# A change to a kernel

A Trainium2 kernel in raw Bass. Each change is traced through the code before it is run; then its result is given, and at the end why.

## The inputs

From the reference program:

~~~python
kernel_name = 'mk_xattn_seq_d4_seqx_r8_b01fb3'
~~~

The reference program's inputs, by name, type and shape:

~~~text
x: float32 [8, 256, 256]
ctx_2048: float32 [8, 64, 256]
mask_BxS2_bf1: bool [8, 64]
mask_Bx1xSxS2_ff0: float32 [8, 1, 256, 64]
L0_xattn_Wq: float32 [256, 256]
L0_xattn_Wk: float32 [256, 256]
L0_xattn_Wv: float32 [256, 256]
L0_xattn_Wo: float32 [256, 256]
L0_xattn_ln_gamma: float32 [256]
L0_xattn_ln_beta: float32 [256]
L0_xattn_gate: float32 [1]
L1_xattn_Wq: float32 [256, 256]
L1_xattn_bq: float32 [256]
L1_xattn_Wk: float32 [256, 64]
L1_xattn_bk: float32 [64]
L1_xattn_Wv: float32 [256, 64]
L1_xattn_bv: float32 [64]
L1_xattn_Wo: float32 [256, 256]
L1_xattn_bo: float32 [256]
L1_xattn_gamma: float32 [256]
L1_xattn_beta: float32 [256]
L2_xattn_ln1_w: float32 [256]
L2_xattn_ln1_b: float32 [256]
L2_xattn_q_w: float32 [256, 256]
L2_xattn_q_b: float32 [256]
L2_xattn_k_w: float32 [256, 256]
L2_xattn_k_b: float32 [256]
L2_xattn_v_w: float32 [256, 256]
L2_xattn_v_b: float32 [256]
L2_xattn_cproj_w: float32 [256, 256]
L2_xattn_cproj_b: float32 [256]
L2_xattn_ln2_w: float32 [256]
L2_xattn_ln2_b: float32 [256]
L2_xattn_fc_w: float32 [256, 1024]
L2_xattn_fc_b: float32 [1024]
L2_xattn_proj_w: float32 [1024, 256]
L2_xattn_proj_b: float32 [256]
L3_xattn_ln1_scale: float32 [256]
L3_xattn_ln1_offset: float32 [256]
L3_xattn_wq1: float32 [256, 2048]
L3_xattn_bq1: float32 [2048]
L3_xattn_wk1: float32 [256, 2048]
L3_xattn_bk1: float32 [2048]
L3_xattn_wv1: float32 [256, 2048]
L3_xattn_bv1: float32 [2048]
L3_xattn_wo1: float32 [2048, 256]
L3_xattn_bo1: float32 [256]
L3_xattn_bias_k1: float32 [1, 1, 16, 128]
L3_xattn_bias_v1: float32 [1, 1, 16, 128]
L3_xattn_ln2_scale: float32 [256]
L3_xattn_ln2_offset: float32 [256]
L3_xattn_wq2: float32 [256, 2048]
L3_xattn_bq2: float32 [2048]
L3_xattn_wk2: float32 [256, 2048]
L3_xattn_bk2: float32 [2048]
L3_xattn_wv2: float32 [256, 2048]
L3_xattn_bv2: float32 [2048]
L3_xattn_wo2: float32 [2048, 256]
L3_xattn_bo2: float32 [256]
L3_xattn_bias_k2: float32 [1, 1, 16, 128]
L3_xattn_bias_v2: float32 [1, 1, 16, 128]
L3_xattn_ln_mlp_scale: float32 [256]
L3_xattn_ln_mlp_offset: float32 [256]
L3_xattn_w_fc1: float32 [256, 1024]
L3_xattn_b_fc1: float32 [1024]
L3_xattn_w_fc2: float32 [1024, 256]
L3_xattn_b_fc2: float32 [256]
~~~

## The kernel

This version passes the check below. Parts that the changes do not touch are left out, as marked.

~~~python
from contextlib import ExitStack
import concourse.bass as bass
from concourse import mybir
F32 = mybir.dt.float32
F32R = mybir.dt.float32r
BF16 = mybir.dt.bfloat16
U8 = mybir.dt.uint8
ALU = mybir.AluOpType
ACT = mybir.ActivationFunctionType
X = mybir.AxisListType.X
P = 128
D = 256
DC = D // P
B, T, S = 8, 256, 64
TT = T // P
# ... lines 16 to 22 left out
BANK = 512
# ... lines 24 to 43 left out
NU = len(UNITS)
# ... lines 45 to 59 left out
        self.engine, self.known = engine, {}
    def wait_ge(self, sem, value):
        if self.known.get(sem.name, 0) < value:
            self.known[sem.name] = value
            self.engine.wait_ge(sem, value)
# ... lines 65 to 78 left out
def build(nc, A, out):
    with ExitStack() as ctx:
        def sb(name, shape, dt=F32):
            return ctx.enter_context(nc.sbuf_tensor(name, shape, dt))
        def sem(name):
            return ctx.enter_context(nc.semaphore(name))
        sc = [ctx.enter_context(nc.psum_tensor(f"scores{i}", [P, GS], F32)) for i in range(2)]
        work = [ctx.enter_context(nc.psum_tensor(f"work{i}", [P, BANK], F32)) for i in range(4)]
# ... lines 87 to 217 left out
        def xb(b):
            return x[:, TT * b:TT * (b + 1), :]
# ... lines 220 to 229 left out
        s_out = sem("s_out")
        pe_ctx, pe_key, pe_v, pe_x, pe_q = (sem(f"pe_{n}") for n in ("ctx", "key", "v", "x", "q"))
        pe_sc, pe_pT, pe_av, pe_rT, pe_wo, pe_bo = (sem(f"pe_{n}") for n in ("sc", "pT", "av", "rT", "wo", "bo"))
        pe_mx, pe_f1, pe_f2, pe_bias = (sem(f"pe_{n}") for n in ("mx", "f1", "f2", "bias"))
# ... lines 234 to 245 left out
        d_mT, d_mr, d_lT, d_bias = (sem(f"d_{n}") for n in ("mT", "mr", "lT", "bias"))
# ... lines 247 to 251 left out
        p_const, p_rstd, p_kd, p_half, p_sum, p_spr = (sem(f"p_{n}") for n in ("const", "rstd", "kd", "half", "sum", "spr"))
        p_xb, p_mul, p_l1, p_xm, p_xl, p_pr = (sem(f"p_{n}") for n in ("xb", "mul", "l1", "xm", "xl", "pr"))
# ... lines 254 to 262 left out
        order += [("m3", b) for b in range(B)]
        LN = {what: i for i, what in enumerate(order)}
        def ends_on_act(what):
            return what[0] in ("l1", "l2", "in") or what in (("m3", 0), ("m3", 1))
# ... lines 267 to 293 left out
        def step_banks(j):
            return [work[0], work[1], work[2], work[3]] if j % 2 == 0 else [work[2], work[3], work[0], work[1]]
        def key_bank(i):
            return fbank[i] if i < 4 else step_banks(i - 4)[0]
        def places_of_quarters():
            places, used_until = {}, [-4 * PAIRS] * N_PLACES
            for i in range(8 * PAIRS):
                n, g = divmod(i, 4)
                both = sorted(sorted(range(N_PLACES), key=lambda k: used_until[k])[:2])
                assert max(used_until[k] for k in both) <= i - 4
                places[n, g] = *both, max(0, *(used_until[k] + 1 for k in both))
                for bb, k in enumerate(both):
                    used_until[k] = 4 * n + 2 * bb + 1
            return places
        PLACES = places_of_quarters()
        def both_keys(i, c, part):
            first, second, _ = PLACES[divmod(i, 4)]
            a, b = place_at[first] + part, place_at[second] + part
            return all_keys[:, a:b + 1:b - a, c, :].rearrange("p b (h k) -> p b h k", h=4)
        def both_values(i, q, part):
            first, second, _ = PLACES[divmod(i, 4)]
            a, b = value_at[first] + part, value_at[second] + part
            return all_values[:, a:b + 1:b - a, q, :]
        def attention_of(i):
            n, g = divmod(i, 4)
            return 1 + n // PAIRS, n, g
        def spread_done(u):
            n = sum(1 for w in range(u + 1) if w + 1 < NU and UNITS[w + 1][0] == 1)
            return (a_spr, n) if u + 1 < NU and UNITS[u + 1][0] == 1 else (p_spr, u + 1 - n)
        def in_pairs(u):
            return u > 0 and UNITS[u - 1][0] != 1 and (u == NU or UNITS[u][0] != 1)
        def reciprocals_bank(u):
# ... lines 326 to 331 stand in the diff
            return range(FIRST[u - 1] + LAYERS[UNITS[u - 1][0]]["tiles"] // 2, FIRST[u]) if 0 < u <= NU else range(0)
        def sync(e):
            e = Waits(e)
            def load(name, dst, src):
                nc.sync.dma_start(dst, src).then_inc(s_in[name], 16)
            ctx_tiles = A["ctx"].rearrange("(n p) d -> p n d", p=P)
            load("ctx0", ctx_raw[:, 0:1, :], ctx_tiles[:, 0:1, :])
            load("cols", cols[:, :], A["cols"])
            load("ident", ident[:, :], A["ident"])
            load("l0_wk", w_small["l0_wk"], A["l0_wk"])
            load("l0_wq", w_small["l0_wq"], A["l0_wq"])
            load("xT0", xT[:, 0, :, :], A["xT"][:, 0, :, :])
            load("ctx", ctx_raw[:, 1:, :], ctx_tiles[:, 1:, :])
            load("head16", head_of_row[16], A["head16"])
            load("mask", mask_u8[0:1, :], A["mask"])
            load("mask", mask_u8[S:S + 1, :], A["mask"])
            load("l0_wv", w_small["l0_wv"], A["l0_wv"])
            load("half", half_of_row, A["half"])
            load("xT1", xT[:, 1, :, :], A["xT"][:, 1, :, :])
            load("xT2", xT[:, 2:, :, :], A["xT"][:, 2:, :, :])
            load("l0_wo", w_small["l0_wo"], A["l0_wo"])
            load("x", x[:, :, :], A["x"].rearrange("(n p) d -> p n d", p=P))
            load("head8", head_of_row[8], A["head8"])
            load("ctxT", ctxT[:, :, :], A["ctxT"])
            load("rows_early", rows_early, A["rows"][0:ROWS_EARLY, :].unsqueeze(0).broadcast_to([P, ROWS_EARLY, D]))
            load("rows_late", rows_late[:, :, :],
                 A["rows"][ROWS_EARLY:, :].unsqueeze(0).broadcast_to([P, len(ROWS) - ROWS_EARLY, D]))
            load("mask_tok", mask_tok, A["mask_tok"].rearrange("(n p) s -> p n s", p=P))
            for i in (1, 2):
                for k in "kvqo":
                    load(f"l{i}_w{k}", w_small[f"l{i}_w{k}"], A[f"l{i}_w{k}"])
# ... lines 363 to 375 left out
            e.wait_ge(d_res, NU)
            load("ln_rows", ln_rows, A["ln_rows"].rearrange("(k a) d -> k a d", k=2).unsqueeze(0).broadcast_to([P, 2, 2, D]))
            for g in range(4):
                if g < 2:
                    load_quarter("k", g)
                load_w3(1, g, "qo")
            e.wait_ge(pe_f1, 4 * B)
            for i in range(2):
                load_quarter("v", i)
            last = 4 * (PAIRS - 1)
            for i in range(2, 8 * PAIRS + 2):
                if i < 8 * PAIRS:
                    e.wait_ge(pe_kp, i - 1)
                    load_quarter("k", i)
                if i >= 4:
                    e.wait_ge(pe_vp, i - 3)
                    load_quarter("v", i - 2)
                if i in (5, 7, 9, 11):
                    q = (i - 5) // 2
                    e.wait_ge(d_wt, H3)
                    if q > 0:
                        e.wait_ge(d_vs, H3 + 4 * q)
                    load("l3_wo_sums", wq_products, A["l3_wo2"].rearrange("p (h d) -> p h d", h=H3)[:, 4 * q:4 * q + 4, :])
                g = i - 2 - last
                if 0 <= g < 4:
                    e.wait_ge(pe_pk, 2 * (last + g) + 2)
                    load_w3(2, g, "q")
                if 2 <= g < 6:
                    e.wait_ge(pe_pv, 2 * (last + g - 2) + 2)
                    load_w3(2, g - 2, "o")
            e.wait_ge(pe_pk, 2 * 8 * PAIRS)
# ... lines 407 to 416 stand in the diff
            def transposes(bank, src):
                for t in range(TT):
                    for c in range(DC):
                        last = tr(bank[:, c * T + t * P:c * T + (t + 1) * P], src[:, t, c * P:(c + 1) * P], ident[:, :])
                return last
            def context(c, bank):
                for n in range(1, CN):
                    last = tr(bank[:, n * P:(n + 1) * P], ctx_norm[:, n, c * P:(c + 1) * P], ident[:, :])
                last.then_inc(pe_ctx, 1)
            def first_context():
                e.wait_ge(s_in["ident"], 16)
                e.wait_ge(*NORMS["ctx0"])
                for c in range(DC):
                    last = tr(work[0][:, c * P:(c + 1) * P], ctx_norm[:, 0, c * P:(c + 1) * P], ident[:, :])
                last.then_inc(pe_ctx0, 1)
            def first_keys():
                e.wait_ge(s_in["l0_wk"], 16)
                e.wait_ge(d_aT0, 2)
                for o in range(DC):
                    for c in range(DC):
                        last = mm(work[2][:, o * P:(o + 1) * P], w_small["l0_wk"][:, c, o * P:(o + 1) * P], aT[:, c, 0:P],
                                  start=(c == 0), stop=(c == DC - 1))
                last.then_inc(pe_key0, 1)
            def keys(layer, o, bank):
                L = LAYERS[layer]
                e.wait_ge(s_in[f"l{layer}_wk"], 16)
                if layer == 0:
                    e.wait_ge(d_aT, 2)
                    e.wait_ge(a_vd, 2)
                    e.wait_ge(a_qT, 2)
                else:
# ... lines 448 to 453 left out
            def output_bias(layer):
# ... lines 455 to 457 left out
                for c in range(DC):
                    last = mm(work[2][:, 0:D], col(f"l{layer}_bv", c).broadcast_to([P, P]), w_small[f"l{layer}_wo"][:, c, :],
                              start=(c == 0), stop=(c == DC - 1))
                last.then_inc(pe_bo, 1)
            def values(u):
# ... lines 463 to 466 left out
                bank = work[2] if u == 1 else work[3]
# ... lines 468 to 485 left out
            def source(u):
# ... lines 487 to 491 left out
                if layer == 1:
                    e.wait_ge(d_res, u - B + 1)
                    src = xb(b)
# ... lines 495 to 497 left out
                transposes(work[2], src).then_inc(pe_x, 1)
            def queries(u):
# ... lines 500 to 512 left out
                for o in range(DC):
                    for c in range(DC):
                        last = mm(work[3][:, o * T:(o + 1) * T], w[:, c, o * P:(o + 1) * P], src[:, c, :],
# ... lines 516 to 557 left out
            def probs_transposed(k):
# ... lines 559 to 564 left out
                for half in range(2):
                    e.wait_ge(a_pT, 2 * (k - 1) + half + 1)
                    for q in range(4):
                        last = tr(work[half][:, q * P:(q + 1) * P], probs[k % 4][:, (4 * half + q) * P:(4 * half + q + 1) * P],
# ... lines 569 to 582 left out
            def weighted(u):
# ... lines 584 to 593 left out
                for g in range(LAYERS[layer]["tiles"] // 2):
                    pT = probsT[group_of(FIRST[u] + 2 * g) % 3]
                    for i in range(2):
                        for r in range(4):
                            q = 2 * r + i if layer == 1 else 4 * i + r
                            c = g if layer == 1 else i
                            last = mm(work[2][32 * r:32 * r + 32, c * T:(c + 1) * T], vd[:, 8 * g + q, :], pT[:, q, :, :],
                                      start=(layer != 1 or i == 0), stop=(layer != 1 or i == 1), skip_group_check=True)
                    last.then_inc(pe_av, 1)
            def output(u):
# ... lines 604 to 607 left out
                if layer == 1:
                    e.wait_ge(d_part, 9)
                    e.wait_ge(p_const, 6)
                    mm(work[2][:, :], ones_bf[0:96, :], bias_parts[0:96, :].unsqueeze(1).broadcast_to([96, TT, D]),
                       start=True, stop=False, skip_group_check=True)
                for t in range(TT):
                    for c in range(DC):
                        last = mm(work[2][:, t * D:(t + 1) * D], oT_bufs[u % 2][:, c, t * P:(t + 1) * P], w[:, c, :],
                                  start=(layer != 1 and c == 0), stop=(c == DC - 1), skip_group_check=True)
                last.then_inc(pe_wo, 1)
            def next_layer(u):
                if u + 3 < NU and UNITS[u + 3][1] == 0:
                    layer = UNITS[u + 3][0]
                    e.wait_ge(d_res, u - 1)
                    keys(layer, 0, work[2])
# ... lines 623 to 626 left out
                    keys(layer, 1, work[3])
                    output_bias(layer)
            def products(bank, stationary, moving, start, stop):
                (s_hi, s_lo), (m_hi, m_lo) = stationary, moving
                mm(bank, s_hi, m_hi, start=start, stop=False)
                mm(bank, s_hi, m_lo, start=False, stop=False)
                return mm(bank, s_lo, m_hi, start=False, stop=stop)
            def mlp_source(b):
                e.wait_ge(*NORMS["m2", b])
                if b == 0:
                    e.wait_ge(a_qT, NU)
                elif b == 2:
                    e.wait_ge(d_res, NU)
                elif b == 1:
                    e.wait_ge(d_mT, 2)
                else:
                    e.wait_ge(d_mT, 2 * (b - 2) + 2)
                transposes(mlp_bank(b), norm[(B + b) % 3]).then_inc(pe_mx, 1)
            def hidden(b, f):
# ... lines 646 to 653 left out
                for j in range(2):
                    for c in range(DC):
                        last = products(fbank[f][:, j * T:(j + 1) * T],
# ... lines 657 to 659 left out
            def projected(b):
# ... lines 661 to 667 left out
                else:
                    e.wait_ge(d_mr, b - 1)
                for t in range(TT):
                    for f in range(FC):
                        last = products(work[b % 2][:, t * D:(t + 1) * D],
                                        [v[:, f, t * P:(t + 1) * P] for v in m2_hid[b % 2]],
                                        [w[:, f, :] for w in m2_w2], f == 0, f == FC - 1)
                last.then_inc(pe_f2, 1)
# ... lines 676 to 678 left out
            for u in range(NU + 1):
# ... lines 680 to 709 left out
                    queries(u + 1)
                    weighted(u - 1)
                    reciprocals_transposed(u - 1)
                else:
                    for k in late:
                        probs_transposed(k)
                    if u == 0:
                        e.wait_ge(*NORMS["ctx"])
                        for c in range(DC):
                            context(c, work[c])
                    elif u == 1:
                        keys(0, 0, work[2])
                    if tiles:
                        both_scores(u, 1)
                    next_layer(u)
                    if u == 0:
                        values(0)
                        values(1)
                    elif u == 1:
                        keys(0, 1, work[3])
                    if B <= u + 2 < NU:
                        source(u + 2)
                    if u == NU:
                        hidden(0, 0)
                    if u > 0:
                        reciprocals_transposed(u - 1)
                        if u + 1 < NU:
                            values(u + 1)
                        weighted(u - 1)
                    if u == NU:
                        hidden(0, 1)
# ... lines 741 to 750 stand in the diff
            hidden(0, 3)
            for b in range(1, B):
                hidden(b, 0)
                hidden(b, 1)
                if b + 1 < B:
                    mlp_source(b + 1)
                hidden(b, 2)
                projected(b - 1)
                hidden(b, 3)
            def project(w, i, bank):
                a, n, g = attention_of(i)
                p = n % PAIRS
                for h in range(4):
                    for c in range(DC):
                        last = mm(bank[:, h * P:(h + 1) * P], w[:, c, h * K3:(h + 1) * K3],
                                  ctxT[:, c, p * P:(p + 1) * P], start=(c == 0), stop=(c == DC - 1))
                return last
            def first_free(j):
                e.wait_ge(d_mr, B)
                e.wait_ge(d_kl, 2 * keys_before(j))
                e.wait_ge(d_vl, 2 * values_before(j) - 1)
                e.wait_ge(d_lr, tiles_before(j - 1))
            def second_free(j):
                e.wait_ge(d_mr, B)
                e.wait_ge(d_kl, 2 * keys_before(j))
                e.wait_ge(d_vl, 2 * values_before(j))
                e.wait_ge(d_lT, inputs_before(j - 1))
            def third_free(j):
                if j > -4:
                    e.wait_ge(d_mr, B)
                e.wait_ge(a_lk, keys_before(j))
                e.wait_ge(d_lr, tiles_before(j))
            def fourth_free(j):
                if j > -4:
                    e.wait_ge(d_mr, B)
# ... lines 786 to 803 left out
            def tile_scores(j):
# ... lines 805 to 812 left out
                for g in range(4):
                    k = place_at[PLACES[n, g][bb]]
                    for c in range(DC):
                        last = products(sc[j % 2][:, g * QUARTER:(g + 1) * QUARTER],
# ... lines 817 to 867 left out
            def tile_output(j):
                n, bb = j // 4, j // 2 % 2
                for q in range(GH // 2):
# ... lines 871 to 873 left out
                    last = products(step_banks(j + 1)[0][:, 0:D], [v[:, q, :] for v in pT_l3],
# ... lines 875 to 888 left out
            def last_source(b):
                bank = work[2 + b % 2]
                e.wait_ge(*NORMS["m3", b])
                if b >= 2:
                    e.wait_ge(d_mT, 2 * (B + b - 2) + 2)
                    e.wait_ge(d_lr, 4 * B - 1)
                elif b == 0:
                    third_free(4 * B - 2)
                else:
                    e.wait_ge(d_tl, 8 * B - 2)
                transposes(bank, fixed[2 + b % 2]).then_inc(pe_mx, 1)
            def last_hidden(b, f):
                e.wait_ge(a_sh, B + b + 1)
                e.wait_ge(d_sl, B + b + 1)
                e.wait_ge(a_wh, 8 + 4)
                e.wait_ge(p_wl, 4)
                if b > 0:
                    e.wait_ge(a_g, 4 * (B + b - 1) + f + 1)
                else:
                    e.wait_ge(d_lsub, 4 * B - 1 + f // 2)
                for j in range(2):
                    for c in range(DC):
                        last = products(fbank[f][:, j * T:(j + 1) * T],
                                        [w[:, c, (2 * f + j) * P:(2 * f + j + 1) * P] for w in w1_parts],
                                        [v[:, c, :] for v in src_parts[b % 2]], c == 0, c == DC - 1)
                last.then_inc(pe_f1, 1)
            def last_projected(b):
                e.wait_ge(a_hh, 4 * (B + b) + 4)
                e.wait_ge(d_hl, 4 * (B + b) + 4)
                e.wait_ge(a_wh, 16)
                e.wait_ge(p_wl, 8)
                if b < 2:
                    e.wait_ge(d_tl, 8 * B)
                    e.wait_ge(d_vl, 16 * PAIRS)
                    e.wait_ge(d_lr, 4 * B)
                else:
# ... lines 925 to 934 stand in the diff
            for j in STEPS:
                key, value, i = key_of(j), value_of(j), input_of(j)
                if key is not None and key >= 2:
                    key_projection(j, key)
                if value is not None:
                    value_projection(j, value)
                if tile_of(j) is not None and j < 4 * B - 1:
                    tile_scores(j)
                if key is not None:
                    key_products(j, key)
                if j == 4 * B - 2:
                    last_source(0)
                elif j == 4 * B - 1:
                    last_hidden(0, 0)
                elif j == 4 * B:
                    last_hidden(0, 2)
                    last_source(1)
                if tile_of(j - 1) is not None:
                    tile_transposed(j - 1)
                if j == 4 * B - 2:
                    tile_scores(j + 1)
                elif j == 4 * B - 1:
                    last_hidden(0, 1)
                elif j == 4 * B:
                    last_hidden(0, 3)
                if value is not None:
                    value_products(j, value)
                if tile_of(j - 1) is not None:
                    tile_output(j - 1)
                if i is not None:
                    tile_source(j, i)
                if j in (-1, 15):
                    value_constants(j, 1 if j < 0 else 2)
            for b in range(1, B):
                last_hidden(b, 0)
                last_hidden(b, 1)
# ... lines 971 to 980 stand in the diff
            e = Waits(e)
            v = nc.vector
            bn = agg = 0
            def ln_stats(what, src, tiles):
                nonlocal bn, agg
                st = stat[LN[what] % 4]
                before = order[LN[what] - 4] if LN[what] >= 4 else None
                if before in NORMS and NORMS[before][0] is a_norm:
                    e.wait_ge(*NORMS[before])
                for t in range(tiles):
                    v.bn_stats(st[:, 12 * t:12 * t + 6], src[:, t, :]).then_inc(d_bn, 1)
                for t in range(tiles):
                    bn, agg = bn + 1, agg + 1
                    e.wait_ge(d_bn, bn)
                    v.bn_aggr(st[:, 12 * t + 6:12 * t + 8], st[:, 12 * t:12 * t + 6]).then_inc(d_agg, 1)
            def ln_finish(what, src, dst, tiles):
                st = stat[LN[what] % 4]
                e.wait_ge(p_rstd, LN[what] + 1)
                for t in range(tiles):
                    last = v.tensor_scalar(dst[:, t, :], src[:, t, :], st[:, 12 * t + 6:12 * t + 7],
                                           st[:, 12 * t + 9:12 * t + 10], ALU.subtract, ALU.mult)
                last.then_inc(d_norm, 1)
            def affine(bank, dst, gamma, beta, done):
                for c in range(DC):
                    v.tensor_scalar(dst[:, c, :], bank[:, c * T:(c + 1) * T], col(gamma, c), col(beta, c), ALU.mult,
                                    ALU.add).then_inc(done, 1)
            e.wait_ge(s_in["ctx0"], 16)
            ln_stats("ctx0", ctx_raw, 1)
            ln_finish("ctx0", ctx_raw, ctx_norm, 1)
            e.wait_ge(s_in["cols"], 16)
            e.wait_ge(pe_ctx0, 1)
            for c in range(DC):
                v.tensor_scalar(aT[:, c, 0:P], work[0][:, c * P:(c + 1) * P], col("l0_g", c), col("l0_b", c), ALU.mult,
                                ALU.add).then_inc(d_aT0, 1)
# ... lines 1015 to 1018 left out
            for i, row_of in enumerate((slice(0, 1), slice(S, S + 1))):
                v.tensor_scalar(mask_row["l2"][row_of, :], mask_u8[row_of, :], -1.0, -LOWEST, ALU.add,
# ... lines 1021 to 1026 left out
            for c in range(DC):
                e.wait_ge(pe_ctx, c + 1)
                v.tensor_scalar(aT[:, c, P:], work[c][:, P:], col("l0_g", c), col("l0_b", c), ALU.mult,
                                ALU.add).then_inc(d_aT, 1)
            def tile_max(k, g, t):
# ... lines 1032 to 1039 left out
                if layer == 1:
# ... lines 1041 to 1047 left out
                    last = v.scalar_tensor_tensor(out=masked, in0=s3, scalar=LAYERS[1]["scale"], in1=msk, op0=ALU.mult,
                                                  op1=ALU.add)
# ... lines 1050 to 1074 left out
            def tile_sums(k):
# ... lines 1076 to 1083 left out
                v.tensor_reduce(sums[u % 2][:, k - FIRST[u], :], src, X, ALU.add).then_inc(d_ts, 1)
# ... lines 1085 to 1090 left out
            def unit_normal(u):
# ... lines 1092 to 1094 left out
                v.tensor_tensor(flat(oT_bufs[u % 2]), work[2][:, :], recT_bufs[u % 2], ALU.mult).then_inc(d_o, 1)
            def unit_residual(u):
                layer, b = UNITS[u]
                y3 = work[2][:, :].rearrange("p (t d) -> p t d", t=TT)
                e.wait_ge(pe_wo, u + 1)
                if layer == 0:
                    e.wait_ge(a_gate, 1)
                    e.wait_ge(s_in["x"], 16)
                    v.scalar_tensor_tensor(out=xb(b), in0=y3, scalar=tanh_gate[:, 0:1], in1=xb(b), op0=ALU.mult,
                                           op1=ALU.add).then_inc(d_res, 1)
                else:
                    if layer == 2:
                        e.wait_ge(p_xb, b + 1)
                    v.tensor_tensor(xb(b), y3, xb(b), ALU.add).then_inc(d_res, 1)
            def output_bias(layer):
                e.wait_ge(pe_bo, layer)
                e.wait_ge(s_in["rows_early"], 16)
                v.tensor_tensor(row(f"l{layer}_bo"), work[2][:, 0:D], row(f"l{layer}_bo"), ALU.add).then_inc(d_bo, 1)
# ... lines 1113 to 1132 left out
            def mlp_stats(b):
                e.wait_ge(d_res, 2 * B + b + 1)
                ln_stats(("m2", b), xb(b), TT)
            def mlp_norm(b):
# ... lines 1137 to 1140 left out
                ln_finish(("m2", b), xb(b), norm[(B + b) % 3], TT)
# ... lines 1142 to 1171 left out
            for u in range(NU + 2):
# ... lines 1173 to 1176 left out
                if len(tiles) == 4:
# ... lines 1178 to 1180 left out
                    if ended[0] == 1:
                        e.wait_ge(d_res, u - 1)
                        ln_stats(("l1", ended[1]), xb(ended[1]), TT)
# ... lines 1184 to 1190 left out
                    if coming[0] == 2:
                        b = coming[1]
                        e.wait_ge(p_l1, b + 1)
                        ln_stats(("l2", b), xb(b), TT)
# ... lines 1195 to 1214 left out
                if ended[0] == 1:
                    e.wait_ge(d_res, u - 1)
                    ln_stats(("l1", ended[1]), xb(ended[1]), TT)
# ... lines 1218 to 1232 left out
                if coming[0] == 2:
                    b = coming[1]
                    e.wait_ge(p_l1, b + 1)
                    ln_stats(("l2", b), xb(b), TT)
# ... lines 1237 to 1263 left out
            def mlp_residual(i):
                b = i % B
                e.wait_ge(pe_f2, i + 1)
                e.wait_ge(p_xm, i + 1)
                v.tensor_tensor(xb(b), work[b % 2][:, :].rearrange("p (t d) -> p t d", t=TT), xb(b),
                                ALU.add).then_inc(d_mr, 1)
            def wq_sums(a, g):
# ... lines 1271 to 1278 left out
                for h in range(4):
                    v.tensor_tensor_reduce(wq_products[:, h, :], w3_wq[:, 4 * g + h, :], ln_rows[:, 1, a - 1, :], 1.0 / D,
                                           col(f"l3_bq{a}", 4 * g + h), ALU.mult, ALU.add,
                                           wq_bias[n % 2][:, h:h + 1]).then_inc(d_wt, 1)
            def wq_biased(a, g):
# ... lines 1284 to 1286 left out
                v.tensor_tensor(w, w, wq_bias[n % 2].unsqueeze(2).broadcast_to([P, 4, D]), ALU.add).then_inc(d_wq, 1)
            def value_sums(a, q):
# ... lines 1289 to 1293 left out
                for h in range(4 * q, 4 * q + 4):
# ... lines 1295 to 1300 left out
                    else:
                        e.wait_ge(d_vs, n)
                        v.scalar_tensor_tensor(value_sum, w, col(f"l3_vb{a}", h), value_sum, ALU.mult,
                                               ALU.add).then_inc(d_vs, 1)
# ... lines 1305 to 1309 left out
            for b in range(B):
# ... lines 1311 to 1326 left out
                if b > 0:
                    mlp_residual(b - 1)
                mlp_hidden_low(b, 3)
            def tile_norm(i):
                b = i % B
                if i < B:
                    e.wait_ge(d_mr, b + 1)
                else:
                    e.wait_ge(d_lr, 2 * b + 2)
                ln_stats(("in", i), xb(b), TT)
# ... lines 1337 to 1340 left out
            mlp_residual(B - 1)
            def tile_source(i):
# ... lines 1343 to 1349 left out
                v.tensor_scalar(high, bank, 1.0, None, ALU.add).then_inc(d_lh, 1)
                e.wait_ge(d_lh, i + 1)
                v.scalar_tensor_tensor(out=low, in0=bank, scalar=1.0, in1=high.bitcast(F32), op0=ALU.add,
# ... lines 1353 to 1385 left out
            def tile_sums(j):
# ... lines 1387 to 1392 left out
                v.tensor_reduce(den, e3, X, ALU.add).then_inc(d_sum, 1)
                e.wait_ge(d_sum, j + 1)
                v.tensor_tensor(den, den, pr[:, GS:GS + H3], ALU.add).then_inc(d_den, 1)
                e.wait_ge(d_den, j + 1)
                v.reciprocal(r, den).then_inc(d_lrec, 1)
            def tile_residual(j):
# ... lines 1399 to 1401 left out
                v.tensor_tensor(xb(b)[:, t, :], step_banks(j + 1)[0][:, 0:D], xb(b)[:, t, :],
                                ALU.add).then_inc(d_lr, 1)
            def value_constants(j, a):
                e.wait_ge(pe_bias, a)
                e.wait_ge(s_in["rows_late"], 16)
                v.tensor_tensor(row(f"l3_bo{a}"), step_banks(j)[1][:, 0:D], row(f"l3_bo{a}"),
                                ALU.add).then_inc(d_bias, 1)
            def last_norm(b):
                e.wait_ge(d_lr, 4 * B // 2 + 2 * b + 2)
                if b >= 2:
                    e.wait_ge(pe_mx, B + b - 1)
                ln_stats(("m3", b), xb(b), TT)
            def last_normal(b):
                ln_finish(("m3", b), xb(b), fixed[2 + b % 2], TT)
            def last_affine(b):
                e.wait_ge(pe_mx, B + b + 1)
                if b < 2:
                    e.wait_ge(pe_ls, 2 * (2 * B - 2 + b) + 2)
                else:
                    e.wait_ge(a_sh, B + b - 1)
                affine(work[2 + b % 2], fixed[b % 2], "l3_gm", "l3_bm", d_mT)
            def last_low(b):
                e.wait_ge(a_sh, B + b + 1)
                e.wait_ge(d_mT, 2 * (B + b) + 2)
                v.tensor_tensor(src_parts[b % 2][1], fixed[b % 2], src_parts[b % 2][0].bitcast(F32),
                                ALU.subtract).then_inc(d_sl, 1)
            def hidden_low(b, f):
                e.wait_ge(a_hh, 4 * (B + b) + f + 1)
                hi, lo = (p[:, 2 * f:2 * f + 2, :] for p in hid_parts[b % 2])
                v.tensor_tensor(lo, hid_whole[f], hi.bitcast(F32), ALU.subtract).then_inc(d_hl, 1)
            for j in STEPS:
                i = input_of(j)
                ahead = (j + 4) // 2 if j % 2 == 0 and 0 <= j < 4 * B - 4 else None
                if tile_of(j) is not None:
                    tile_max_over(j)
                if j == -4:
                    for key in range(2):
                        key_low(key)
                elif j > -3 and key_of(j) is not None:
                    key_low(key_of(j))
                if j == 4 * B - 1:
# ... lines 1443 to 1448 stand in the diff
                    tile_low(j - 1)
                if j == 4 * B:
                    hidden_low(0, 1)
                if tile_of(j) is not None and j < 4 * B - 1:
                    tile_shifted(j)
                if j == 4 * B - 2:
                    last_affine(0)
                if value_of(j) is not None:
                    value_low(value_of(j))
                if j == -4:
                    value_sums(1, 3)
                if j in (1, 3, 5, 7):
                    value_sums(2, j // 2)
                if 11 <= j < 15:
                    wq_biased(2, j - 11)
                if 10 <= j < 14:
                    wq_sums(2, j - 10)
                if ahead is not None:
                    tile_norm(ahead)
                if tile_of(j) is not None:
                    tile_sums(j)
                if j == 4 * B - 2:
                    last_low(0)
                if j == 4 * B:
                    last_low(1)
                if tile_of(j - 1) is not None and j != 4 * B - 2:
                    tile_residual(j - 1)
                if i is not None:
                    tile_source(i)
                if j in (-1, 15):
                    value_constants(j, 1 if j < 0 else 2)
                if j in (4 * B - 4, 4 * B - 3):
                    last_norm(j - 4 * B + 4)
            for b in range(B):
                if b > 0:
                    hidden_low(b, 0)
                    if b + 1 < B:
                        last_affine(b + 1)
                    hidden_low(b, 1)
                    if b + 1 < B:
# ... lines 1489 to 1500 stand in the diff
            def unit_source(u):
                dst = srcT[u % 3]
                e.wait_ge(pe_x, u - B + 1)
                if u >= B + 3:
                    e.wait_ge(pe_q, u - 2)
                if UNITS[u][0] < 2:
                    last = act(dst, work[2][:, :].rearrange("p (c t) -> p c t", c=DC), ACT.Copy)
                else:
                    for c in range(DC):
                        last = act(dst[:, c, :], work[2][:, c * T:(c + 1) * T], ACT.Identity, bias=col("l2_b1", c),
                                   scale=col("l2_g1", c))
                last.then_inc(a_sT, 1)
            def unit_queries(u):
                bq = LAYERS[UNITS[u][0]]["bq"]
                dst = qT_bufs[u % 3]
                e.wait_ge(pe_q, u + 1)
                if u >= 3:
                    e.wait_ge(pe_sc, FIRST[u - 2])
                if bq is None:
                    last = act(dst, work[3][:, :].rearrange("p (c t) -> p c t", c=DC), ACT.Copy)
                else:
                    for c in range(DC):
                        last = act(dst[:, c, :], work[3][:, c * T:(c + 1) * T], ACT.Identity, bias=col(bq, c))
                last.then_inc(a_qT, 1)
            def unit_keys(layer, o, bank):
                bk = LAYERS[layer]["bk"]
                n = slice(P if layer == 0 else 0, CTX)
                dst = kT_small[layer % 2][:, o, n]
                e.wait_ge(pe_key, 2 * layer + o + 1)
                if layer == 2:
                    e.wait_ge(p_kd, B)
# ... lines 1532 to 1535 left out
            def unit_values(u):
# ... lines 1537 to 1544 left out
                bank = work[2] if u == 1 else work[3]
                for h in range(2):
                    if layer == 1:
                        src = work[3][:, 0:D].rearrange("p (q e h m) -> p q e h m", e=2, h=2, m=8)[:, :, :, h, :]
# ... lines 1549 to 1579 left out
            def probs_out(k):
                pT, t = probsT[group_of(k) % 3], k % 2
                for half in range(2):
                    e.wait_ge(pe_pT, 2 * k + half + 1)
                    e.wait_ge(pe_av, group_of(k) - 2)
                    act(pT[:, 4 * half:4 * half + 4, t, :], work[half][:, :].rearrange("p (q n) -> p q n", n=P),
# ... lines 1586 to 1615 left out
            def next_layer(u):
                if u + 3 < NU and UNITS[u + 3][1] == 0:
                    for o in range(DC):
                        unit_keys(UNITS[u + 3][0], o, work[2 + o])
# ... lines 1620 to 1622 left out
            act(kT_small[0][:, :, 0:P], work[2][:, 0:DC * P].rearrange("p (o n) -> p o n", n=P), ACT.Copy).then_inc(a_key0, 1)
            unit_queries(0)
            unit_values(0)
            for u in range(NU + 1):
# ... lines 1627 to 1629 left out
                if len(tiles) == 4:
# ... lines 1631 to 1646 left out
                    if ended[0] == 1:
                        ln_finish(("l1", ended[1]), xb(ended[1]), xb(ended[1]))
                    if coming[0] == 2:
# ... lines 1650 to 1652 left out
                        ln_finish(("l2", b), xb(b), norm[b % 3])
# ... lines 1654 to 1665 left out
                else:
# ... lines 1667 to 1669 left out
                    if u == 1:
                        for o in range(DC):
                            unit_keys(0, o, work[2 + o])
# ... lines 1673 to 1692 left out
                if ended[0] == 1:
                    ln_finish(("l1", ended[1]), xb(ended[1]), xb(ended[1]))
                if u + 2 < NU and UNITS[u + 2][0] == 1:
                    key_diagonal(u + 2)
                if coming[0] == 2:
# ... lines 1698 to 1700 left out
                    ln_finish(("l2", b), xb(b), norm[b % 3])
# ... lines 1702 to 1704 left out
            def mlp_hidden(b, f):
# ... lines 1706 to 1719 left out
                if b >= 2:
                    e.wait_ge(pe_f2, b - 1)
# ... lines 1722 to 1738 left out
            def key_products(i):
                e.wait_ge(pe_f2, B)
# ... lines 1741 to 1754 left out
            def value_products(i):
                e.wait_ge(d_mr, B)
# ... lines 1757 to 1761 left out
            def tile_norm(i):
# ... lines 1763 to 1766 left out
                ln_finish(("in", i), xb(i % B), fixed[2 + i % 2])
            def last_norm(b):
                e.wait_ge(pe_lx, 2 * B - 1 + b)
                ln_finish(("m3", b), xb(b), fixed[2 + b % 2])
# ... lines 1771 to 1796 left out
            def last_hidden(b, f):
# ... lines 1798 to 1808 left out
                if b >= 2:
                    e.wait_ge(pe_f2, B + b - 1)
# ... lines 1811 to 1816 left out
            for j in STEPS:
# ... lines 1818 to 1832 left out
                if j == 4 * B - 2:
                    last_norm(1)
# ... lines 1835 to 1843 left out
                if j == 4 * B - 3:
                    last_norm(0)
# ... lines 1846 to 1857 left out
        def gpsimd(e):
            e = Waits(e)
            g = nc.gpsimd
            def rstd(what, tiles):
                per_tile = stat[LN[what] % 4][:, 0:12 * tiles].rearrange("p (t k) -> p t k", k=12)
                e.wait_ge(d_agg, AGGREGATES[what])
                g.tensor_scalar(per_tile[:, :, 8], per_tile[:, :, 7], 1e-6 if what[0] == "l1" else 1e-5, None,
                                ALU.add).then_inc(p_var, 1)
                e.wait_ge(p_var, VARIANCES[what])
                g.tensor_tensor(per_tile[:, :, 9], per_tile[:, :, 8], minus_half[:, 0:tiles], ALU.pow).then_inc(p_rstd, 1)
                if ends_on_act(what):
                    g.tensor_scalar(per_tile[:, :, 11], per_tile[:, :, 6], -1.0, None, ALU.mult).then_inc(p_var, 1)
                    e.wait_ge(p_var, VARIANCES[what] + 1)
                    e.wait_ge(p_rstd, LN[what] + 1)
                    g.tensor_tensor(per_tile[:, :, 10], per_tile[:, :, 11], per_tile[:, :, 9], ALU.mult).then_inc(p_shift, 1)
# ... lines 1873 to 1895 left out
            def tile_sums(k):
# ... lines 1897 to 1900 left out
                g.tensor_tensor(halves, e3[:, :, 0:n], e3[:, :, n:S], ALU.add).then_inc(p_half, 1)
                e.wait_ge(p_half, quartered(k + 1))
                e.wait_ge(d_ts, k - 1)
                g.tensor_tensor(quarters[k % 2], halves[:, :, 0:n // 2], halves[:, :, n // 2:n], ALU.add).then_inc(p_sum, 1)
# ... lines 1905 to 1909 left out
            def add_row(b, name, done):
                g.tensor_tensor(xb(b), xb(b), row(name).unsqueeze(1).broadcast_to([P, TT, D]), ALU.add).then_inc(done, 1)
# ... lines 1912 to 1916 left out
            def norm_affine(b):
                e.wait_ge(*NORMS["l1", b])
                g.tensor_tensor(xb(b), xb(b), row("l1_g").unsqueeze(1).broadcast_to([P, TT, D]), ALU.mult).then_inc(p_mul, 1)
                e.wait_ge(p_mul, b + 1)
                add_row(b, "l1_b", p_l1)
            def mlp_bias(b):
                e.wait_ge(*NORMS["m2", b])
                e.wait_ge(s_in["rows_late"], 16)
                add_row(b, "l2_pb", p_xm)
# ... lines 1926 to 1932 left out
            rstd("ctx0", 1)
            rstd("ctx", CN - 1)
            key_diagonal(0)
            key_diagonal(1)
            for u in range(NU + 2):
# ... lines 1938 to 1945 left out
                if len(tiles) == 4:
                    if ended[0] == 1:
                        rstd(("l1", ended[1]), TT)
# ... lines 1949 to 1951 left out
                    if coming[0] == 2:
                        rstd(("l2", coming[1]), TT)
# ... lines 1954 to 1968 left out
                if ended[0] == 1:
                    rstd(("l1", ended[1]), TT)
                if u == 2 * B:
                    rstd(("l2", coming[1]), TT)
                if NU - 3 <= u < NU - 1:
                    rstd(("m2", u - NU + 3), TT)
                if u == NU:
                    rstd(("m2", 2), TT)
# ... lines 1977 to 1986 left out
                if coming[0] == 2 and u != 2 * B:
                    rstd(("l2", coming[1]), TT)
# ... lines 1989 to 1998 left out
            for b in range(2, B):
                if b > 2:
                    rstd(("m2", b), TT)
                mlp_bias(b)
                if b >= 4:
                    wq_scaled(1, b - 4)
            def weight_low(w, q):
                both = w1_parts if w == 0 else w2_parts
                n = raw.shape[2] // 4
                e.wait_ge(a_wh, 8 + 4 * w + q + 1)
                g.tensor_tensor(flat(both[1])[:, q * n:(q + 1) * n], raw[:, w, q * n:(q + 1) * n],
                                flat(both[0])[:, q * n:(q + 1) * n].bitcast(F32), ALU.subtract).then_inc(p_wl, 1)
            for j in STEPS:
                ahead = (j + 4) // 2 if j % 2 == 0 and j + 4 < 4 * B else None
                if ahead is not None:
                    rstd(("in", ahead), TT)
                if j == 4 * B - 1:
                    weight_low(1, 0)
                    weight_low(1, 1)
                if tile_of(j) is not None:
                    pr = probs_l3[j % 3][:, 0:GS].rearrange("p (h s) -> p h s", s=S)
                    e.wait_ge(d_lrec, j + 1)
                    g.tensor_tensor(pr, pr, smax[j % 2][:, 32:48].unsqueeze(2).broadcast_to([P, H3, S]),
                                    ALU.mult).then_inc(p_pr, 1)
                if 10 <= j < 14:
                    wq_scaled(2, j - 10)
                i = input_of(j - 2)
                if i is not None:
                    a = 1 + i // B
                    e.wait_ge(*NORMS["in", i])
                    e.wait_ge(d_bias, a)
                    add_row(i % B, f"l3_bo{a}", p_xl)
                if j in (4 * B - 4, 4 * B - 3):
                    rstd(("m3", j - 4 * B + 4), TT)
                if j == 4 * B - 3:
                    for q in range(4):
# ... lines 2035 to 2043 stand in the diff
        with nc.Block() as block:
            block.sync(sync)
            block.tensor(tensor)
            block.vector(vector)
            block.scalar(scalar)
            block.gpsimd(gpsimd)
def kernel(**inputs):
    import numpy as np
    import concourse.bacc as bacc
    from concourse.bass_utils import run_bass_kernel_spmd
    v = {k: np.asarray(a) for k, a in inputs.items()}
    def rows_first(w):
        return np.ascontiguousarray(w.reshape(-1, P, w.shape[1]).transpose(1, 0, 2).reshape(P, -1))
    def per_group(w):
        w = w.reshape(-1, 8, 1, 8)
        return np.broadcast_to(w, (w.shape[0], 8, 4, 8)).reshape(w.shape[0], D)
    def heads_placed(w):
        return w.reshape(-1, 2, 2, 64).swapaxes(1, 2).reshape(w.shape)
    a = {"x": v["x"].reshape(B * T, D), "xT": v["x"].reshape(B, T, DC, P).transpose(3, 0, 2, 1),
         "ctxT": v["ctx_2048"].reshape(CTX, DC, P).transpose(2, 1, 0), "ctx": v["ctx_2048"].reshape(CTX, D),
         "mask": v["mask_BxS2_bf1"].view(np.uint8).reshape(1, CTX),
         "mask_tok": v["mask_Bx1xSxS2_ff0"].reshape(B * T, S)}
    for n, w in (("q", "Wq"), ("k", "Wk"), ("v", "Wv"), ("o", "Wo")):
        m = v[f"L0_xattn_{w}"].T
        a[f"l0_w{n}"] = rows_first(heads_placed(m) if n in "qk" else m)
        m = v[f"L1_xattn_{w}"]
        a[f"l1_w{n}"] = rows_first(per_group(m) if n in "kv" else m)
        m = v["L2_xattn_cproj_w" if n == "o" else f"L2_xattn_{n}_w"]
        a[f"l2_w{n}"] = rows_first(heads_placed(m) if n in "qk" else m)
    a["l2_fc"], a["l2_pr"] = rows_first(v["L2_xattn_fc_w"]), rows_first(v["L2_xattn_proj_w"])
# ... lines 2074 to 2117 left out
~~~

## The check

Each version is built for the chip and then run in the instruction-level simulator with its race detector on. The run must end, and the outputs must be finite and agree with the reference within bounds. A version can fail by a data race, a semaphore race, a deadlock, NaN or inf, wrong values, a read of memory that it has not written, or a refusal by the build. The simulator fills memory that was never written with NaN and refuses most reads of bytes that still belong to an earlier tile. The race detector takes semaphore waits and drains, with what follows from them, as order. Queue order serves between TensorE's matmuls and transposes, except in the row-tile case below; on another engine it does not order a compute instruction's write after an earlier compute instruction's read, whatever the distance. It also counts as data races, when nothing orders them, two engines on one PSUM bank and 32-partition quadrant, reads included; two matmuls from different row tiles of one tiling mode into one bank and quadrant; and two Pool instructions in which different Q7 cores both read or both write the same 16 partitions, the cores being counted from each operand's start partition. A wait on an engine's compute instruction covers its earlier compute instructions. Most reads of SBUF or PSUM bytes last written under another tensor's name are refused, padding included.

## Change 1, to the kernel above

~~~diff
--- before.py
+++ after.py
@@ -326,6 +326,8 @@
             return work[0] if in_pairs(u + 1) else work[3]
         def mlp_bank(b):
             return work[3] if b == 0 else work[2 + b % 2]
+        def last_bank(b, t):
+            return work[2] if b == B - 1 and t == 1 else work[b % 2]
         def mlp_pieces(u):
             return [u - 17] if 17 <= u < 25 else []
         def late_tiles(u):
@@ -407,10 +409,14 @@
             load("l3_fc", raw[:, 0, :], A["l3_fc"])
             load("l3_pr", raw[:, 1, :], A["l3_pr"])
             y = out.rearrange("(n p) d -> p n d", p=P)
-            for b in range(B):
+            for b in range(B - 1):
                 e.wait_ge(d_mr, B + b + 1)
                 nc.sync.dma_start(y[:, TT * b:TT * (b + 1), :], xb(b)).then_inc(s_out, 16)
-            e.wait_ge(s_out, 16 * B)
+            for t in range(TT):
+                i = TT * (B - 1) + t
+                e.wait_ge(d_mr, 2 * B + t)
+                nc.sync.dma_start(y[:, i:i + 1, :], x[:, i:i + 1, :]).then_inc(s_out, 16)
+            e.wait_ge(s_out, 16 * (B - 1 + TT))
         def tensor(e):
             e = Waits(e)
             mm, tr = nc.tensor.matmul, nc.tensor.transpose
@@ -741,10 +747,10 @@
                         mlp_source(1)
                     if u + 1 < NU:
                         queries(u + 1)
+                if u == NU - 1:
+                    mlp_source(0)
                 if tiles:
                     probs_transposed(tiles[0])
-                if u == NU - 1:
-                    mlp_source(0)
                 if u > 0:
                     output(u - 1)
             hidden(0, 2)
@@ -925,10 +931,11 @@
                     e.wait_ge(d_mr, B + b - 1)
                 for t in range(TT):
                     for f in range(FC):
-                        last = products(work[b % 2][:, t * D:(t + 1) * D],
+                        last = products(last_bank(b, t)[:, t * D:(t + 1) * D],
                                         [v[:, f, t * P:(t + 1) * P] for v in hid_parts[b % 2]],
                                         [w[:, f, :] for w in w2_parts], f == 0, f == FC - 1)
-                last.then_inc(pe_f2, 1)
+                    if t == TT - 1 or b == B - 1:
+                        last.then_inc(pe_f2, 1)
             for i in range(2):
                 key_projection(i - 4, i)
             projected(B - 1)
@@ -971,10 +978,10 @@
                 if b + 1 < B:
                     last_source(b + 1)
                 last_hidden(b, 2)
-                if b == 1:
+                if b in (1, B - 1):
                     last_hidden(b, 3)
                 last_projected(b - 1)
-                if b > 1:
+                if 1 < b < B - 1:
                     last_hidden(b, 3)
             last_projected(B - 1)
         def vector(e):
@@ -1443,6 +1450,7 @@
                     tile_residual(j - 2)
                     tile_shifted(j)
                 if j == 4 * B:
+                    last_norm(2)
                     last_affine(1)
                     hidden_low(0, 0)
                 if tile_of(j - 1) is not None:
@@ -1489,12 +1497,17 @@
                         last_low(b + 1)
                 hidden_low(b, 2)
                 if b + 2 < B:
-                    last_norm(b + 2)
+                    if b > 0:
+                        last_norm(b + 2)
                     last_normal(b + 2)
                 if b > 0:
                     mlp_residual(B + b - 1)
                 hidden_low(b, 3)
-            mlp_residual(2 * B - 1)
+            for t in range(TT):
+                e.wait_ge(pe_f2, 2 * B + t)
+                e.wait_ge(p_xm, 2 * B)
+                v.tensor_tensor(xb(B - 1)[:, t, :], last_bank(B - 1, t)[:, t * D:(t + 1) * D], xb(B - 1)[:, t, :],
+                                ALU.add).then_inc(d_mr, 1)
         def scalar(e):
             e = Waits(e)
             act = nc.scalar.activation
@@ -2035,9 +2048,10 @@
                         weight_low(0, q)
                 elif j == 4 * B - 1:
                     weight_low(1, 2)
+                    rstd(("m3", 2), TT)
                     weight_low(1, 3)
             for b in range(B):
-                if b >= 2:
+                if b > 2:
                     rstd(("m3", b), TT)
                 e.wait_ge(*NORMS["m3", b])
                 add_row(b, "l3_pb", p_xm)
~~~

### Trace

1. Hunks in order.
 - `last_bank(b, t)`: `work[2]` for b=7, t=1, otherwise `work[b % 2]`.
 - Output DMAs: b=0..6 whole; tiles 14 and 15 separately on `d_mr` 16 and 17; the final `s_out` wait is 16*9=144.
 - TensorE, u=NU-1: `mlp_source(0)` now precedes `probs_transposed(tiles[0])` (work[3] against work[0], work[1]).
 - `last_projected`: uses `last_bank`; for b=7 both t increment `pe_f2`.
 - TensorE tail: for b=7 `last_hidden(7, 3)` precedes `last_projected(6)`.
 - VectorE: `last_norm(2)` moves to j=32, before `last_affine(1)`; it leaves b=0 of the tail.
 - VectorE end: `mlp_residual(15)` becomes two half adds, each incrementing `d_mr`.
 - Pool: `rstd(("m3", 2))` moves to j=31, between `weight_low(1, 2)` and `weight_low(1, 3)`.

2. Counts of `pe_f2`. `projected` gives 8 and `last_projected(0..6)` gives 15. For b=7, t=0 gives 16 and t=1 gives 17. VectorE waits `2 * B + t` = 16, 17. The other printed waits ask at most `B + b - 1` = 14 (ACT) or i+1 = 15 (residual 14), so no old wait can meet the new increments too early.

3. Counts of `d_mr`. Residuals i=0..14 give 15; the halves give 16 and 17. Sync waits B+b+1 = 9..15 for b=0..6, then 16 and 17. Tile i = 14+t matches `xb(B - 1)[:, t, :]`. Nine DMAs of 16 make 144, the final wait. All nine destinations are disjoint, and the sources have no later writer.

4. Is work[2] free when `last_projected(7)` writes columns 256..511? Its last writer is `last_source(6)`, read by `last_affine(6)`. TensorE has passed `last_hidden(7, f)` with `e.wait_ge(d_sl, B + b + 1)` = 16. That is `last_low(7)` on VectorE, issued after `last_affine(7)`, hence after `last_affine(6)`. The wait covers that read. `last_source(7)` used work[3].

5. Is work[1] free for t=0? `e.wait_ge(d_mr, B + b - 1)` with b=7 is 14, residual i=13, b=5, the previous reader of work[1]. The t=0 add reads work[1] while TensorE writes work[2]: different banks, so the collision rule in the Trainium skill's PSUM page is not touched. Before, both halves shared a bank, which one increment protected. Each matmul group starts with `f == 0` in its own bank, so the clearing of written bits does not cut another group.

6. Half-add operands: [128, 256] fp32 from PSUM, the same shape from SBUF, out to SBUF; one PSUM input, which VectorE accepts. `p_xm` 16 covers all sixteen `add_row` increments, including the one on xb(7).

7. Does the tail order for b=7 make a cycle? TensorE now runs `last_hidden(7, 3)` first. It waits `a_g` >= 4*14+3+1 = 60, the activation of (6, 3). The matmul of (6, 3) was issued in iteration b=6 after `last_projected(5)`. ACT for b=6 asks `pe_f2` 13, available from b=5. VectorE's `hidden_low(6, 3)` follows residual 13, needing `pe_f2` 14 = `last_projected(5)`, also issued. ACT for b=7 asks 14, the same event. Nothing before `a_g` 60 needs `last_projected(6)`. That call then waits `a_hh` 60 and `d_hl` 60, produced in ACT's and VectorE's b=6 iterations. Residual 14 waits for it after `hidden_low(7, 2)`, whose matmul is earlier. No cycle.

8. `last_norm(2)` at j=32. It waits `d_lr` 16+4+2 = 22, tiles 20 and 21, whose residuals VectorE issued by j=22. Its `pe_mx` wait is B+1 = 9, `last_source(0)` at TensorE j=30; VectorE's `last_affine(0)` already needed 9. That wait also protects fixed[2], rewritten by `last_normal(2)`; moving it earlier on the same queue keeps that protection. Stats order stays m3 0, 1, 2, 3, so `bn`, `agg` and the AGGREGATES values keep their sequence.

9. Stat slot: four back from m3,2 is ("in", 14). `ends_on_act` is true for "in", so `ln_stats` waits its `a_norm` value before writing. That ACT read followed Pool's rstd, which followed VectorE's aggregates; the old readers are closed by the wait. xb(2) is next changed by Pool's `add_row(2, "l3_pb", p_xm)` after `NORMS["m3", 2]`, whose `ln_finish` follows the new reads.

10. Can Pool's early rstd close a cycle? At j=31 Pool runs `weight_low(1, 0)` and `(1, 1)`, the tile-31 product with `p_pr` 32, `weight_low(1, 2)`, then rstd, which needs VectorE's j=32 aggregates. VectorE must finish j=31: residual 29, `tile_sums(31)`, residual 30. Residual 30 needs `tile_output(30)` on TensorE at j=31, behind `last_hidden(0, 0)` and `(0, 1)`, which want only `p_wl` 4, supplied at Pool's j=29. The increments held back are `p_wl` 8, asked by `last_projected(0)` in the b=1 tail, and `p_xm` 9 and 10, asked by `mlp_residual(8)` and `mlp_residual(9)` in the tail. VectorE has nothing printed before `last_norm(2)` at j=32 that needs them. Tile 31's product precedes the rstd on Pool. The path is open.

11. Pool's rstd order stays m3 0, 1, 2, then 3 under `if b > 2`, so `p_var` and `p_rstd` numbers agree. m3,2 has no shift part. Neighbouring `weight_low` touches other buffers, all from the same start partition.

12. `mlp_source(0)` earlier. It writes work[3] after `a_qT` NU, ACT's read of the last queries. `values(23)` into work[3] was issued before `queries(23)` at u=22, and reciprocals in pairs use work[0]. The skipped-over call writes work[0] and work[1], so no bank changes hands. The norm input is guarded by `NORMS["m2", 0]`.

13. Could that norm depend on `probs_transposed(tiles[0])`? Pool's rstd for m2,0 is at u=21 and needs VectorE's stats. The line calling `mlp_norm(0)` is left out. In both versions it must precede `unit_residual(22)`, because `output(22)` stands after the source. The printed users of the transposed tile are ACT's `probs_out` and the later `weighted(23)`; no printed VectorE work before that residual needs it. No cycle shows, though part is unseen. `pe_mx` order is unchanged.

14. Weighing: the banks, counts and slots all close. The riskiest new access is the write of work[2] in `last_projected(7)`, closed by `e.wait_ge(d_sl, B + b + 1)`. The remaining risk is a hang through the unseen placement of `mlp_norm(0)` or ACT's waits. The forecast is a pass.

Verdict before the run: it passes the check (chance of passing: 86 in 100).

### Result

The version passed the check. It also gave the right result on a Trainium2 chip.

## Why change 1 passed

A near version failed with a data race:

~~~text
PsumBankConflict: PSUM bank conflict (core 0): DVE READ(work1) and the earlier PE WRITE(work1) both use PSUM bank 5, partitions 0-31, and nothing orders them: the earlier instruction is PE instruction #6114 and engine DVE is only synchronized with PE instructions through #6094.
Prior Instruction I-7534 :  PE Matmult out=[dt.float32@work1_set+256:[[512, 128], [1, 256]]] in=[dt.float32r@w2_low_76_set+1536:[[2048, 128], [1, 256]], dt.float32r@hid1_high_83_set+1664:[[2048, 128], [1, 128]]] start_tensor_calc=False stop_tensor_calc=False tile_size=(128, 128) tile_position=(0, 0) 
[cut]
~~~

From that version to this one:

~~~diff
--- before.py
+++ after.py
@@ -327,4 +327,6 @@
         def mlp_bank(b):
             return work[3] if b == 0 else work[2 + b % 2]
+        def last_bank(b, t):
+            return work[2] if b == B - 1 and t == 1 else work[b % 2]
         def mlp_pieces(u):
             return [u - 17] if 17 <= u < 25 else []
@@ -930,5 +932,5 @@
                 for t in range(TT):
                     for f in range(FC):
-                        last = products(work[b % 2][:, t * D:(t + 1) * D],
+                        last = products(last_bank(b, t)[:, t * D:(t + 1) * D],
                                         [v[:, f, t * P:(t + 1) * P] for v in hid_parts[b % 2]],
                                         [w[:, f, :] for w in w2_parts], f == 0, f == FC - 1)
@@ -1505,5 +1507,5 @@
                 e.wait_ge(pe_f2, 2 * B + t)
                 e.wait_ge(p_xm, 2 * B)
-                v.tensor_tensor(xb(B - 1)[:, t, :], work[(B - 1) % 2][:, t * D:(t + 1) * D], xb(B - 1)[:, t, :],
+                v.tensor_tensor(xb(B - 1)[:, t, :], last_bank(B - 1, t)[:, t * D:(t + 1) * D], xb(B - 1)[:, t, :],
                                 ALU.add).then_inc(d_mr, 1)
         def scalar(e):
~~~

The delicate place is the last batch. `last_projected(7)` now increments `pe_f2` once per half, so VectorE adds half 0 at `pe_f2` 16 while TensorE still computes half 1. The line that keeps this right is `return work[2] if b == B - 1 and t == 1 else work[b % 2]`.

The near version kept both halves in `work[(B - 1) % 2]`, which is `work[1]`. Its message names a DVE read of `work1` against PE #6114, with DVE synchronized only through #6094. The write goes to `work1_set+256`, the t=1 columns. The operand offsets 1536 = 6·256 and 1664 = 6·256+128 give f=6, t=1, high times low: the 20th matmul of that half, and 6094+20 = 6114. So #6094 is the last matmul of half 0. The columns are disjoint, but the bank and quadrant are the same.

The deciding rule is in the message, in the stated check and in the Trainium skill's PSUM page: two engines on one bank and quadrant need an order, whatever the columns.

`work[2]` is free by then. `last_source(6)` wrote it, `last_affine(6)` read it, and `last_hidden(7, f)` waits `d_sl` 16, which `last_low(7)` gives later on VectorE. Before the change, a single increment after both halves protected the shared bank.

The trace in hindsight. The forecast was right. Step 5 decided it, by seeing that the half-0 read and the half-1 writes use different banks; step 4 showed that `work[2]` is free.

Recounted: `pe_f2` 16 and 17, `d_mr` 16 and 17, `s_out` 144, `a_g` 60, `d_lr` 22 and `pe_mx` 9 all hold.

Steps 9, 12 and 13 rest partly on left-out lines: the full `order` list, the reciprocals and the call of `mlp_norm(0)`. The pass settles step 13's open doubt for the simulator: moving `mlp_source(0)` earlier makes no cycle. The chip's right result is separate evidence for that run.

To carry over. When one completion increment over a PSUM bank is split so that a reader starts on the first part, check that the matmuls still to come write another bank, and that the new bank's last reader is covered by a wait; disjoint columns in one bank and quadrant are not enough.
